# A change to a kernel

A Trainium2 kernel in raw Bass. Each change is traced through the code before it is run; then its result is given, and at the end why.

## The inputs

From the reference program:

~~~python
kernel_name = 'mk_cond_seq_d1_seqx_r2_45b632'
~~~

The reference program's inputs, by name, type and shape:

~~~text
x: float32 [2, 2048, 512]
cond_1024: float32 [2, 512]
L0_cond_Wqkv: float32 [512, 1536]
L0_cond_Wproj: float32 [512, 512]
L0_cond_bproj: float32 [512]
L0_cond_W1: float32 [512, 2048]
L0_cond_b1: float32 [2048]
L0_cond_W2: float32 [2048, 512]
L0_cond_b2: float32 [512]
L0_cond_g1: float32 [512]
L0_cond_be1: float32 [512]
L0_cond_g2: float32 [512]
L0_cond_be2: float32 [512]
L0_cond_Wada: float32 [512, 3072]
L0_cond_bada: float32 [3072]
~~~

## The kernel

This version passes the check below. Parts that the changes do not touch are left out, as marked.

~~~python
from contextlib import ExitStack
import concourse.bass as bass
from concourse import mybir
F32 = mybir.dt.float32
F32R = mybir.dt.float32r
BF16 = mybir.dt.bfloat16
ACT = mybir.ActivationFunctionType
ALU = mybir.AluOpType
AX = mybir.AxisListType
P = 128
BATCH, SEQ, D = 2, 2048, 512
HEADS, HD = 16, 32
# ... lines 13 to 16 left out
CH = 512
NCH = TOK // CH
TT = CH // P
GH = P // HD
NG = BATCH * HEADS // GH
KEYT = SEQ // P
QC = SEQ // CH
# ... lines 24 to 34 left out
def await_count(eng, carrier, sem, value):
    eng.wait_ge(sem, value)
    eng.sem_inc(carrier, 1)
class Common:
    def __init__(self, nc, ctx):
        def sb(name, shape, dt=F32):
            return ctx.enter_context(nc.sbuf_tensor(name, shape, dt))
        def dram(name, shape):
            return nc.dram_tensor(name, shape, F32, kind="Internal").ap()
# ... lines 44 to 57 left out
def wave(eng, body, chunks, peel=2):
# ... lines 59 to 69 left out
def phase_qkv(nc, K, x, cond, wada, bada, vecs, wqkv):
    with ExitStack() as ctx:
        def sb(name, shape, dt=F32):
            return ctx.enter_context(nc.sbuf_tensor(name, shape, dt))
# ... lines 74 to 129 left out
        held = sem("a_wait_carrier")
        block = ctx.enter_context(nc.Block())
        def part(w):
            return slice(w * D, (w + 1) * D)
        @block.sync
        def _(sp):
            sp.dma_start(cnd[:, 0, :], cond).then_inc(v_loaded, 16)
            for at, v in vecs:
                n = v.shape[0] // P
                sp.dma_start(vrow[at:at + n, :], v.rearrange("(t p) -> t p", p=P)).then_inc(v_loaded, 16)
# ... lines 140 to 144 left out
            for w in range(3):
                if w == 1:
                    sp.wait_ge(w_loaded[0], 16)
                sp.dma_start(w_raw[:, :, part(w)], wqkv[:, part(w)].rearrange("(t p) n -> p t n", p=P)).then_inc(w_loaded[w], 16)
            load_x(1, 1)
            with nc.sync.Fori(1, NCH // 2) as i:
                for u in range(2):
                    n = 2 * i + u
                    await_count(sp, held, x_free, n - 1)
                    load_x(n, u)
        @block.gpsimd
        def _(pool):
# ... lines 157 to 165 left out
            nc.gpsimd.tensor_tensor(w_lo[:, :, part(1)], w_raw[:, :, part(1)], raw(w_hi[:, :, part(1)]), ALU.subtract).then_inc(w_split[1], 1)
        @block.scalar
        def _(act):
# ... lines 169 to 172 left out
            for w in range(3):
                act.wait_ge(w_loaded[w], 16)
                nc.scalar.activation(w_hi[:, :, part(w)], w_raw[:, :, part(w)], ACT.Copy).then_inc(w_hi_ready, 1)
# ... lines 176 to 178 left out
            def body(n, u, more):
                if more:
                    std(n + 1)
                for j in range(2 * KT):
                    act.wait_ge(acc_ready, NT * n + j + 1 + 1)
                    nc.scalar.activation(st_hi[:, j // KT, j % KT, :], acc[j % 4][:, :], ACT.Copy).then_inc(hi_ready, 1)
                    if j == KT:
                        store_qk(n, 0)
                store_qk(n, 1)
                act.wait_ge(v_ready, n + 1)
                act.dma_start(K.v[bass.ds(n * CH, CH), :].rearrange("(t p) d -> p t d", p=P),
                              st_v[:, :, :]).then_inc(v_stored, 16)
                for half in range(2):
                    act.wait_ge(qk_stored[half], 32 * (n + 1))
                act.wait_ge(v_stored, 16 * (n + 1))
# ... lines 194 to 200 left out
        def _(dve):
# ... lines 202 to 206 left out
            dve.sem_inc(tp_free, 2)
            dve.sem_inc(acc_free, 4)
# ... lines 209 to 211 left out
            nc.vector.tensor_tensor(cnd[:, 2, :], cnd[:, 1, :], cnd[:, 0, :], ALU.mult).then_inc(silu_r, 1)
# ... lines 213 to 217 left out
            def norm(n, u):
                at = [0]
                def lk(ins):
                    at[0] += 1
                    ins.then_inc(chain, 1)
                    dve.wait_ge(chain, n * CHAINS + at[0])
# ... lines 224 to 227 left out
                dve.sem_inc(held, 1)
# ... lines 229 to 231 left out
                nc.vector.tensor_scalar(ve[:, :], mv[:, :, 1], EPS, None, ALU.add).then_inc(var_ready, 1)
# ... lines 233 to 235 left out
                for t in range(TT):
                    nc.vector.tensor_scalar(xn[:, t, :], xs[:, u, t, :], mv[:, t, 0:1], rstd[:, t:t + 1],
                                            ALU.subtract, ALU.mult).then_inc(xn_ready, 1)
                dve.wait_ge(xn_ready, TT * (n + 1))
                dve.sem_inc(x_free, 1)
            def modulate(n, u, t):
                b = n // (NCH // BATCH)
                dve.wait_ge(tp_ready, n * KT + t + 1 + 1)
                nc.vector.tensor_scalar(y32[:, t % 2, :], tp[t % 2][:, :], aff(b, 0, t), aff(b, 1, t),
                                        ALU.mult, ALU.add).then_inc(tp_free, 1)
# ... lines 246 to 254 left out
            def body(n, u, more):
                if more:
                    norm(n + 1, 1 - u)
                    dve.wait_ge(acc_ready, NT * n + 1)
                for j in range(NT):
                    if more and 0 <= j - AHEAD < KT:
                        modulate(n + 1, 1 - u, j - AHEAD)
                    if j < 2 * KT:
                        dve.wait_ge(hi_ready, 2 * KT * n + j + 1)
                        nc.vector.tensor_tensor(st_lo[:, j // KT, j % KT, :], acc[j % 4][:, :],
                                                raw(st_hi[:, j // KT, j % KT, :]), ALU.subtract).then_inc(acc_free, 1)
                    else:
                        dve.wait_ge(acc_ready, NT * n + j + 1 + 1)
                        ins = nc.vector.tensor_copy(st_v[:, j - 2 * KT, :], acc[j % 4][:, :])
                        ins.then_inc(acc_free, 1)
                dve.wait_ge(acc_free, NT * (n + 1) + 4)
                dve.sem_inc(v_ready, 1)
            def w_low(w):
                dve.wait_ge(w_hi_ready, w + 1)
                nc.vector.tensor_tensor(w_lo[:, :, part(w)], w_raw[:, :, part(w)], raw(w_hi[:, :, part(w)]), ALU.subtract).then_inc(w_split[w], 1)
# ... lines 275 to 290 left out
        def _(pe):
# ... lines 292 to 307 left out
            pe.sem_inc(tp_ready, 1)
            pe.sem_inc(acc_ready, 1)
            def turn(n, t):
                pe.wait_ge(tp_free, n * KT + t + 1)
                if t == 0:
                    pe.wait_ge(xn_ready, TT * (n + 1))
                for s in range(TT):
                    ins = nc.tensor.transpose(tp[t % 2][:, s * P:(s + 1) * P], xn[:, s, t * P:(t + 1) * P], K.ident[:, :])
                ins.then_inc(tp_ready, 1)
            def body(n, u, more):
                pe.wait_ge(xm_ready, 2 * KT * (n + 1))
                for j in range(NT):
                    if more and 0 <= j - AHEAD < KT:
                        turn(n + 1, j - AHEAD)
                    pe.wait_ge(acc_free, NT * n + j + 1)
                    if j % KT == 0:
                        pe.wait_ge(w_split[j // KT], 1)
                    for t in range(KT):
                        if j < 2 * KT:
                            cols = slice(j * P, (j + 1) * P)
                            ops = terms(w_hi[:, t, cols], w_lo[:, t, cols], xm_hi[:, u, t, :], xm_lo[:, u, t, :])
                        else:
                            cols = slice((j - 2 * KT) * P, (j - 2 * KT + 1) * P)
                            ops = terms(xm_hi[:, u, t, cols], xm_lo[:, u, t, cols], w_hi[:, t, 2 * D:], w_lo[:, t, 2 * D:])
                        for k, (a, b) in enumerate(ops):
                            ins = nc.tensor.matmul(acc[j % 4][:, :], a, b, start=(t == 0 and k == 0),
                                                   stop=(t == KT - 1 and k == 2))
                    ins.then_inc(acc_ready, 1)
            for t in range(KT):
# ... lines 337 to 343 stand in the diff
        self.NS = len(self.steps)
        self.NB = self.NS // 2
        self.last = [self.steps.index((pos, (c + 1) * TT - 1)) for pos, c in enumerate(self.order)]
        self.last_block = [s // 2 for s in self.last]
        LATER = 3
        self.batch = [[(pos, h, t, kc, min(CH, (c * TT + t + 1) * P - kc * CH))
# ... lines 350 to 363 stand in the diff
            if kt not in pooled:
                self.released.append(done)
            elif kt == pooled[0]:
                self.released.append(done + 1)
            else:
                done += 1
                self.adds.append(s)
                self.released.append(done)
# ... lines 372 to 391 stand in the diff
    def first_direct(self, s):
        pos, _ = self.steps[s]
        return self.direct(s) and not any(self.direct(r) for r in range(s) if self.steps[r][0] == pos)
    def diagonal(self, s):
        pos, kt = self.steps[s]
        return kt >= self.order[pos] * TT
    def mid(self, s):
        pos, kt = self.steps[s]
        return max(0, kt - self.order[pos] * TT) * P
# ... lines 401 to 416 stand in the diff
    L = Plan()
    ROWS, MROWS = 3 * HD, 3 * HD + 2
    BUF = 5
    RING = 3
# ... lines 421 to 427 stand in the diff
    with ExitStack() as ctx:
        def sb(name, shape, dt=F32):
            return ctx.enter_context(nc.sbuf_tensor(name, shape, dt))
# ... lines 431 to 434 left out
        k_st = sb("k_st", [P, 2, GH, SEQ], F32R)
        q_st = sb("q_st", [P, 2, GH, CH], F32R)
        qx_st = sb("qx_st", [P, 2, GH, CH], F32R)
        v_sb = sb("v_sb", [P, 2, KEYT, P])
        prob = sb("prob", [P, BUF, GH, CH])
        psum_k = sb("psum_k", [P, 2, GH, CH])
        o_raw = sb("o_raw", [P, 2, CH])
# ... lines 442 to 448 stand in the diff
        part = sb("part", [P, 2, MROW, QC])
        mcol = sb("mcol", [P, 2, MROW])
        m_hi = sb("m_hi", [MROW, 2, P], F32R)
        m_lo = sb("m_lo", [MROW, 2, P], F32R)
        st = [pb(f"st{i}", [P, CH]) for i in range(RING)]
        mx = [pb(f"mx{i}", [P, CH]) for i in range(RING)]
        o_ps = pb("o_ps", [P, CH])
        r_ps = pb("r_ps", [P, CH])
        ring = mx + st
        ones_ready = sem("b_ones_ready")
        k_loaded = [[sem(f"b_k_loaded{u}{kc}") for kc in range(QC)] for u in range(2)]
# ... lines 460 to 464 left out
        mx_ready = sem("b_mx_ready")
        mx_free = sem("b_mx_free")
# ... lines 467 to 471 left out
        pool_added = sem("b_pool_added")
        r_ready = sem("b_r_ready")
        r_taken = sem("b_r_taken")
        r_inverted = sem("b_r_inverted")
        r_spread = sem("b_r_spread")
        o_copied = sem("b_o_copied")
        o_done = sem("b_o_done")
        o_stored = [sem(f"b_o_stored{u}") for u in range(2)]
        o_sb_free = sem("b_o_sb_free")
# ... lines 481 to 483 left out
        held = sem("b_wait_carrier")
        held_dve = sem("b_dve_wait_carrier")
# ... lines 486 to 489 left out
        def exp_count(g, tiles):
            return GH * L.NS * g + tiles + 1
        def pv_count(g, steps):
            return L.NS * g + steps + BUF
        def add_count(g, n):
            return L.NA * g + n + L.NA
        def mask_count(g, n):
            return L.ND * g + n
        def item_count(g, n):
# ... lines 499 to 512 stand in the diff
                return g // (HEADS // GH), g % (HEADS // GH)
            def load_k(g, u, kc):
                b, gg = place(g)
                cols = slice(kc * CH, (kc + 1) * CH)
                for row, hl in enumerate((0, 1, 0)):
# ... lines 518 to 520 left out
            def load_queries(g, pos, dst, loaded):
# ... lines 522 to 532 left out
            def store_m_load_q(g, pos):
                load_queries(g, pos, q_st, q_loaded)
                await_count(sp, held, m_ready, 2 * (QC * g + pos + 1))
                for hl, t in enumerate((m_hi, m_lo)):
                    sp.dma_start(K.m[pos, hl, :].rearrange("(r n) -> r n", n=P), raw(t[:, pos % 2, :])).then_inc(m_stored, 16)
                await_count(sp, held, m_stored, 32 * (QC * g + pos + 1) + 64)
# ... lines 539 to 545 stand in the diff
                await_count(sp, held, o_done, QC * g + pos + 1 + 2)
                c = L.order[pos]
                sp.dma_start(K.o[bass.ds(g, 1), :, c * CH:(c + 1) * CH].rearrange("g r n -> (g r) n"),
                             o_sb[:, pos % 2, :]).then_inc(o_stored[pos % 2], 16)
            def stored_o(g, pos):
                await_count(sp, held, o_stored[pos % 2], 16 * (2 * g + pos // 2 + 1))
                sp.sem_inc(o_sb_free, 1)
            sp.sem_inc(m_stored, 64)
            load_qx(0, 0)
            for kc in range(QC)[::-1]:
                load_k(0, 0, kc)
            load_qx(0, 1)
            load_v(0, 0)
# ... lines 559 to 565 stand in the diff
                        load_k(g + 1, 1 - u, kc)
                    await_count(sp, held, pv_done, pv_count(g, 0))
                    load_v(g + 1, 1 - u)
                jobs_done(g, 1)
                load_qx(g, 3)
                store_m_load_q(g, 1)
                jobs_done(g, 2)
                if more:
# ... lines 574 to 597 stand in the diff
            nc.gpsimd.memset(raw(k_st[ROWS:MROWS, :, :, :]), 1.0).then_inc(ones_ready, 1)
            pool.sem_inc(pool_added, L.NA)
            def select(g, s):
                n, m = L.selects.index(s), L.mid(s)
                await_count(pool, held_pool, exp_done, exp_count(g, GH * (s + 1)))
                tri = prob[:, s % BUF, :, m:m + P]
                nc.gpsimd.affine_select(out=tri, in_=tri, compare_op=ALU.is_ge, fill=0.0, base=0,
                                        pattern=[[0, GH], [1, P]], channel_multiplier=-1).then_inc(masked, 1)
# ... lines 606 to 623 stand in the diff
                    if s - 1 in L.adds:
                        add(g, s - 1)
            per_group(nc.gpsimd, body)
        @block.scalar
        def _(act):
            act.sem_inc(exp_done, 1)
            act.sem_inc(o_done, 2)
            act.sem_inc(o_copied, 1)
            def exps(g, s):
                m = L.mid(s)
                act.wait_ge(pv_done, pv_count(g, s + 1 - BUF))
                n = L.released[s - BUF] if s >= BUF else L.released[s - BUF] - L.NA
                act.wait_ge(pool_added, add_count(g, n))
                for h in range(GH):
                    n = GH * s + h
                    act.wait_ge(st_ready, st_count(g, n + 1))
                    nc.scalar.activation(prob[:, s % BUF, h, m:], st[n % RING][:, m:], ACT.Exp, scale=SCALE).then_inc(exp_done, 1)
            def load_ada(n):
                act.dma_start(ada[:, n % 2, :, :], wada[:, (M0 + n * KT) * P:(M0 + (n + 1) * KT) * P]
                              .rearrange("(t p) n -> p t n", p=P)).then_inc(ada_loaded[n % 2], 16)
            def copy(g, pos):
# ... lines 645 to 651 stand in the diff
                            exps(g, s)
                        elif more:
                            exps(g + 1, s - L.NS)
                        if not more and s in LOAD_AT:
                            n = LOAD_AT.index(s) + 2
                            act.wait_ge(mod_ready, n - 1)
                            load_ada(n)
                    if b - 1 in L.last_block:
                        copy(g, L.last_block.index(b - 1))
# ... lines 661 to 663 left out
            exps(0, 1)
            per_group(nc.scalar, body)
        @block.vector
# ... lines 667 to 691 stand in the diff
                dve.wait_ge(m_ready, 2 * n + 1)
                nc.vector.scalar_tensor_tensor(out=m_lo[:, pos % 2, :], in0=m, scalar=-1.0, in1=raw(m_hi[:, pos % 2, :]),
# ... lines 694 to 732 stand in the diff
            links = [0]
            def link(ins):
                links[0] += 1
                ins.then_inc(chain, 1)
                dve.wait_ge(chain, links[0])
            for b in range(BATCH):
                link(nc.vector.tensor_tensor(K.mod[:, b, M0:M1], mod_ps[:, b, :], K.vcol[:, V_BADA + M0:V_BADA + M1], ALU.add))
                link(nc.vector.tensor_scalar(one_sc[:, b, :], K.mod[:, b, M_SCM:M_SCM + KT], 1.0, None, ALU.add))
                link(nc.vector.tensor_tensor(K.aff2[:, b, 0, :], one_sc[:, b, :], K.vcol[:, V_G2:V_G2 + KT], ALU.mult))
                link(nc.vector.tensor_tensor(K.aff2[:, b, 1, :], one_sc[:, b, :], K.vcol[:, V_BE2:V_BE2 + KT], ALU.mult))
                link(nc.vector.tensor_tensor(K.aff2[:, b, 1, :], K.aff2[:, b, 1, :], K.mod[:, b, M_SHM:M_SHM + KT], ALU.add))
        @block.tensor
        def _(pe):
# ... lines 746 to 752 stand in the diff
                    pe.wait_ge(mcol_ready, QC * g + it + 1)
                    nc.tensor.transpose(out[0:MROW, 0:P], mcol[:, it % 2, :], K.ident[:, :]).then_inc(mx_ready, 1)
                    return
                pos, h, t, kc, w = it
                if it is L.batch[pos][0]:
                    pe.wait_ge(qx_loaded[pos % 2], 48 * (2 * g + pos // 2 + 1))
                if pos == 0 and h == t == 0:
# ... lines 760 to 768 stand in the diff
                if kt == 0:
                    pe.wait_ge(q_loaded[pos % 2], 64 * (2 * g + pos // 2 + 1))
                for h in range(GH):
                    n = GH * s + h
                    pe.wait_ge(exp_done, exp_count(g, before(n)))
                    nc.tensor.matmul(st[n % RING][:, m:], k_st[0:MROWS, u, h, kt * P:(kt + 1) * P],
                                     q_st[0:MROWS, pos % 2, h, m:], start=True, stop=True).then_inc(st_ready, 1)
                    between(h)
            def product(g, u, s):
# ... lines 778 to 782 left out
                if kt == 0:
                    pe.wait_ge(o_copied, QC * g + pos + 1)
                pe.wait_ge(exp_done, exp_count(g, GH * (s + 1)))
                if L.diagonal(s):
                    pe.wait_ge(masked, mask_count(g, L.selects.index(s) + 1))
# ... lines 788 to 791 left out
                if L.direct(s):
                    opens = L.first_direct(s)
                    if opens:
                        pe.wait_ge(r_taken, QC * g + pos + 1)
# ... lines 796 to 801 left out
            def total(g, s, pos):
                if pos == QC - 1:
                    pe.wait_ge(pv_done, pv_count(g, s + 1))
                    pe.sem_inc(r_ready, 1)
                    return
                n = sum(r <= s for r in L.adds)
                pe.wait_ge(pool_added, add_count(g, n))
                for h in range(GH):
                    ins = nc.tensor.matmul(r_ps[h * HD:(h + 1) * HD, :], K.ones[:, 0:HD], psum_k[:, pos % 2, h, :],
                                           start=False, stop=True)
                ins.then_inc(r_ready, 1)
            def modulation(s):
                for n, at in enumerate(MOD_AT):
                    for j in range((s - at) * EACH, min((s - at + 1) * EACH, KT * KT)):
                        if j < 0:
                            continue
# ... lines 818 to 851 stand in the diff
def phase_project(nc, K, x, wproj, bproj):
    with ExitStack() as ctx:
        def sb(name, shape, dt=F32):
            return ctx.enter_context(nc.sbuf_tensor(name, shape, dt))
# ... lines 856 to 905 left out
        held = sem("c_wait_carrier")
        block = ctx.enter_context(nc.Block())
        @block.sync
        def _(sp):
# ... lines 910 to 917 left out
            def store_x2(n, u):
                await_count(sp, held, x2_ready, TT * (n + 1))
                sp.dma_start(K.x2[bass.ds(n * CH, CH), :].rearrange("(t p) d -> p t d", p=P), xs[:, u, :, :]).then_inc(x2_stored[u], 16)
            def body(n, u, left):
                if left > 2:
                    await_count(sp, held, lo_ready, KT * (n + 2))
                    load_o(n + 3, 1 - u)
                if left > 1:
                    await_count(sp, held, xn_ready, TT * (n + 1))
                    await_count(sp, held, x2_stored[u], 16 * (n // 2) + 16)
                    load_x(n + 2, u)
                if left:
                    store_x2(n + 1, 1 - u)
                await_count(sp, held, y_ready, KT * (n + 1) + 2)
                sp.dma_start(K.xm2[:, bass.ds(n * CH, CH)].rearrange("(t p) n -> p t n", p=P), y[:, u, :, :]).then_inc(y_stored[u], 16)
# ... lines 933 to 935 left out
            for u in range(2):
                sp.sem_inc(y_stored[u], 16)
            await_count(sp, held, lo_ready, KT)
# ... lines 939 to 945 left out
        def _(pool):
# ... lines 947 to 950 left out
            def add(n, u):
                pool.wait_ge(x_loaded[u], 16 * (n // 2) + 16)
                for t in range(TT):
                    pool.wait_ge(acc_free, TT * n + t + 1)
                    nc.gpsimd.tensor_tensor(xs[:, u, t, :], gated[:, t, :], xs[:, u, t, :], ALU.add).then_inc(x2_ready, 1)
            def body(n, u, left):
                if left:
                    add(n + 1, 1 - u)
                if left > 2:
                    low(n + 3, 1 - u)
# ... lines 961 to 966 left out
        def _(act):
# ... lines 968 to 977 left out
            def body(n, u, left):
                if left > 2:
                    act.wait_ge(acc_ready, TT * (n + 2))
                    high(n + 3, 1 - u)
                if left:
                    std(n + 1)
# ... lines 984 to 990 left out
        def _(dve):
# ... lines 992 to 997 left out
            for which, m in enumerate((M_GTA, M_GTM)):
                for b in range(BATCH):
                    for t in range(KT):
                        if n >= 2:
                            dve.wait_ge(gate_ready, n - 1)
                        nc.vector.tensor_scalar(diag[:, n % 2, :], K.ident[:, :], K.mod[:, b, m + t:m + t + 1], None,
                                                ALU.mult).then_inc(diag_ready, 1)
# ... lines 1005 to 1013 left out
            dve.sem_inc(y_ready, 2)
# ... lines 1015 to 1019 left out
            def gating(n, u):
                for t in range(TT):
                    dve.wait_ge(acc_ready, TT * n + t + 1)
                    nc.vector.tensor_tensor(gated[:, t, :], acc[t][:, :], of_batch(n, gate, 0, None, slice(None)),
                                            ALU.mult).then_inc(acc_free, 1)
            def norm(n, u):
                at = [0]
                def lk(ins):
                    at[0] += 1
                    ins.then_inc(chain, 1)
                    dve.wait_ge(chain, n * CHAINS + base + at[0])
# ... lines 1031 to 1034 left out
                dve.sem_inc(held, 1)
# ... lines 1036 to 1038 left out
                nc.vector.tensor_scalar(ve[:, :], mv[:, :, 1], EPS, None, ALU.add).then_inc(var_ready, 1)
                dve.wait_ge(sd_ready, n + 1)
                newton_rstd(nc, dve, lk, ve[:, :], sd[:, :], rstd[:, :], tmp[:, :])
                for t in range(TT):
                    nc.vector.tensor_scalar(xn[:, t, :], xs[:, u, t, :], mv[:, t, 0:1], rstd[:, t:t + 1],
                                            ALU.subtract, ALU.mult).then_inc(xn_ready, 1)
            def modulate(n, u):
                dve.wait_ge(y_stored[u], 16 * (n // 2) + 16)
                for t in range(KT):
                    dve.wait_ge(tp_ready, n * KT + t + 1)
                    nc.vector.tensor_scalar(y[:, u, t, :], tp[t % 2][:, :], of_batch(n, K.aff2, None, 0, slice(t, t + 1)),
                                            of_batch(n, K.aff2, None, 1, slice(t, t + 1)), ALU.mult, ALU.add).then_inc(y_ready, 1)
            def body(n, u, left):
                if left:
                    dve.wait_ge(x2_ready, TT * (n + 1))
                    gating(n + 1, 1 - u)
                modulate(n, u)
                if left:
                    norm(n + 1, 1 - u)
# ... lines 1058 to 1061 left out
        def _(pe):
# ... lines 1063 to 1078 left out
            def turn(n, t):
                pe.wait_ge(y_ready, n * KT + t + 1)
                if t == 0:
                    pe.wait_ge(xn_ready, TT * (n + 1))
                for s in range(TT):
                    ins = nc.tensor.transpose(tp[t % 2][:, s * P:(s + 1) * P], xn[:, s, t * P:(t + 1) * P], K.ident[:, :])
                ins.then_inc(tp_ready, 1)
            def body(n, u, left):
                for s in range(TT):
                    for t in range(2 * s, min(2 * s + 2, KT)):
                        turn(n, t)
                    if left > 1:
                        pe.wait_ge(acc_free, TT * (n + 1) + s + 1)
                        project(n + 2, u, s)
# ... lines 1093 to 1098 left out
def phase_mlp(nc, K, w1, w2, b2, out):
    with ExitStack() as ctx:
        def sb(name, shape, dt=F32):
            return ctx.enter_context(nc.sbuf_tensor(name, shape, dt))
# ... lines 1103 to 1106 left out
        PIECE = CH
# ... lines 1108 to 1149 left out
        held = sem("m_wait_carrier")
# ... lines 1151 to 1157 left out
        def _(sp):
            def load_piece(i):
                k, half = i // 4, i % 2 * 2 * P
                src = w1[half:half + 2 * P, k * PIECE:(k + 1) * PIECE] if i % 4 < 2 else \
                    w2[k * CH + half:k * CH + half + 2 * P, :]
                sp.dma_start(staged(i), src.rearrange("(t p) n -> p t n", p=P)).then_inc(w_loaded[i % 2], 16)
# ... lines 1164 to 1171 left out
            for i in range(2, 4 * NP):
                await_count(sp, held, w_split, i - 1)
                load_piece(i)
            await_count(sp, held, w_split, 4 * NP)
            load_x(0)
            def body(n, more):
                if more:
                    await_count(sp, held, xm_split, KT * (n + 1))
                    load_xm(n + 1)
                await_count(sp, held, out_ready, TT * (n + 1))
                sp.dma_start(out[bass.ds(n * CH, CH), :].rearrange("(t p) d -> p t d", p=P), xs[:, :, :]).then_inc(out_stored, 16)
                await_count(sp, held, out_stored, 16 * (n + 1))
                if more:
                    load_x(n + 1)
# ... lines 1186 to 1189 left out
        def _(pool):
            pass
        @block.scalar
        def _(act):
# ... lines 1194 to 1227 left out
        def _(dve):
# ... lines 1229 to 1239 left out
            def finish(n, gate, gated_bias):
                dve.wait_ge(x_loaded, 16 * (n + 1))
                for s in range(TT):
                    nc.vector.tensor_tensor(xs[:, s, :], gated_bias, xs[:, s, :], ALU.add).then_inc(x_ready, 1)
                dve.wait_ge(x_ready, TT * (n + 1))
                for s in range(TT):
                    dve.wait_ge(acc_ready, TT * n + s + 1)
                    nc.vector.tensor_tensor(gated[:, 0, :], acc[s][:, :], gate, ALU.mult).then_inc(acc_free, 1)
                    dve.wait_ge(acc_free, TT * n + s + 1 + TT)
                    nc.vector.tensor_tensor(xs[:, s, :], gated[:, 0, :], xs[:, s, :], ALU.add).then_inc(out_ready, 1)
# ... lines 1250 to 1258 left out
            dve.sem_inc(hid_free, 4)
            dve.sem_inc(g_ready, 2)
            dve.wait_ge(rows_ready, 1)
            for b in range(BATCH):
                nc.vector.tensor_tensor(gbias[:, b, :], acc[0][:, :], K.gate[:, 1, b, :], ALU.mult).then_inc(gbias_ready, 1)
            dve.wait_ge(gbias_ready, BATCH)
            dve.sem_inc(acc_free, TT)
# ... lines 1266 to 1281 left out
        def _(pe):
            pe.sem_inc(used, 4)
# ... lines 1284 to 1286 left out
            def multiply(n, j):
# ... lines 1288 to 1301 left out
                else:
                    pe.wait_ge(acc_ready, TT * (n + 1))
                    pe.sem_inc(used, 1)
# ... lines 1305 to 1339 left out
def kernel(**inputs):
# ... lines 1341 to 1346 left out
    for name in _INS:
        a = _np.ascontiguousarray(inputs[name])
        arrays[f"in_{name}_dram"] = a
        args.append(nc.dram_tensor(f"in_{name}_dram", a.shape, _mybir.dt.from_np(a.dtype), kind="ExternalInput").ap())
    for i, (shape, dtype) in enumerate(_OUTS):
        dt = _mybir.dt.from_np(_np.dtype(dtype))
        args.append(nc.dram_tensor(f"out_{i}_dram", shape, dt, kind="ExternalOutput").ap())
# ... lines 1354 to 1356 left out
~~~

## The check

Each version is built for the chip and then run in the instruction-level simulator with its race detector on. The run must end, and the outputs must be finite and agree with the reference within bounds. A version can fail by a data race, a semaphore race, a deadlock, NaN or inf, wrong values, a read of memory that it has not written, or a refusal by the build. The simulator fills memory that was never written with NaN and refuses most reads of bytes that still belong to an earlier tile.

## Change 1, to the kernel above

~~~diff
--- before.py
+++ after.py
@@ -337,7 +337,7 @@
                 turn(0, t)
             wave(nc.tensor, body, NCH)
 class Plan:
-    POOLED = {3: (0, 1, 2, 4, 5, 6, 7, 9, 10, 11, 12), 2: (0, 1, 2, 4, 5, 6, 7, 8), 1: (0, 1, 2, 4), 0: ()}
+    POOLED = {3: (0, 1, 2, 4, 5, 6, 8, 9, 10, 12), 2: (0, 1, 2, 4, 5, 6, 8, 9), 1: (0, 1, 2, 4), 0: ()}
     def __init__(self):
         self.order = list(range(QC))[::-1]
         self.steps = [(pos, kt) for pos, c in enumerate(self.order) for kt in range((c + 1) * TT)]
@@ -350,14 +350,13 @@
                        for kc in range(c + 1)[::-1] for h in range(GH) for t in range(TT)]
                       for pos, c in enumerate(self.order)]
         self.opening = self.batch[0] + [0]
-        self.items = []
+        work = []
         for pos in (*range(1, QC), 0):
-            start = len(self.items)
-            self.items += self.batch[pos]
+            start = len(work)
+            work += self.batch[pos]
             if pos != 1:
-                self.items.insert(start + (LATER if pos else 0), (pos or QC) - 1)
-        self.items.append(0)
-        self.NI = len(self.items)
+                work.insert(start + (LATER if pos else 0), (pos or QC) - 1)
+        work.append(0)
         self.adds, self.released, done = [], [], 0
         for s, (pos, kt) in enumerate(self.steps):
             pooled = self.POOLED[self.order[pos]]
@@ -372,20 +371,37 @@
         self.NA = done
         self.selects = [s for s in range(self.NS) if self.diagonal(s)]
         self.ND = len(self.selects)
-        weight = [GH * max(self.width(s) / 2.4 + 13, 200) + 1.7 * self.width(s) for s in range(self.NS)]
-        FROM, TO = 2, self.NS - 6
-        span = sum(weight[FROM:TO])
-        price = [200 if isinstance(it, int) else it[4] + 70 for it in self.items]
-        total, spent, at, passed = sum(price), 0, 0, 0
-        self.items_at = [[] for _ in self.steps]
-        for s in range(FROM, TO):
-            passed += weight[s]
-            while at < self.NI - 1 and (spent + price[at] / 2) * span <= passed * total:
-                self.items_at[s].append(at)
+        FROM = -3
+        price = [300 if isinstance(it, int) else it[4] + 70 for it in work]
+        weight = {b: self.load(b) for b in range(1, self.NB + 1)}
+        span, total, spent, at, passed = sum(weight.values()), sum(price), 0, 0, 0
+        self.items, self.items_at = [], {b: [] for b in weight}
+        for t in range(FROM, FROM + self.NB):
+            b = t if t >= 1 else t + self.NB
+            passed += weight[b]
+            while at < len(work) and ((spent + price[at] / 2) * span <= passed * total or t == FROM + self.NB - 1):
+                self.items_at[b].append((t < 1, len(self.items)))
+                self.items.append(work[at])
                 spent += price[at]
                 at += 1
-        self.items_at[TO - 1] += range(at, self.NI - 1)
-        self.items_at[TO].append(self.NI - 1)
+            if self.normed(b) is not None:
+                self.items_at[b].append((t < 1, len(self.items)))
+                self.items.append(("norm", self.normed(b)))
+        self.NI = len(self.items)
+        assert self.NI % 3 == 0
+        self.readied = [0]
+        for it in self.items:
+            self.readied.append(self.readied[-1] + (not self.norm(it)))
+        self.NR = self.readied[-1]
+    def load(self, b):
+        own = [s % self.NS for s in (2 * b, 2 * b + 1)]
+        ns = sum(GH * max(self.width(s) / 2.4 + 13, 200) for s in own)
+        ns += sum(1.67 * self.width(s) * (2 if self.direct(s) else 1) + 170 for s in (2 * b - 2, 2 * b - 1))
+        return ns + 870 * (b - 1 in self.last_block[:-1]) - 500 * (self.normed(b) is not None)
+    def normed(self, b):
+        return next((pos for pos in range(QC) if (self.last_block[pos] + 1) % self.NB + 1 == b), None)
+    def norm(self, it):
+        return not isinstance(it, int) and it[0] == "norm"
     def direct(self, s):
         pos, kt = self.steps[s]
         return kt not in self.POOLED[self.order[pos]]
@@ -401,16 +417,16 @@
     def width(self, s):
         return CH - self.mid(s)
     def slot(self, rank, count):
-        return rank * GH // count
-    def stream(self, s, more):
-        if s >= self.NS:
-            return []
-        return [i for i in self.items_at[s] if more or self.group(0, i) == 0]
+        return rank * 2 * GH // count
+    def stream(self, b, more):
+        return [(d, i) for d, i in self.items_at[b] if more or (d == 0 and i < self.own())]
     def own_until(self):
-        return max(s for s in range(self.NS) if self.stream(s, False))
+        return max(b for b in self.items_at if self.stream(b, False))
     def group(self, g, i):
         it = self.items[i]
         return g + (1 if (it if isinstance(it, int) else it[0]) == 0 else 0)
+    def own(self):
+        return self.through(QC - 1) + 1
     def through(self, pos):
         return self.items.index(self.batch[pos][-1]) + 1
 def phase_attention(nc, K, wada):
@@ -421,7 +437,7 @@
     SQ = 32
     M0, M1 = M_GTA, M_GTM + KT
     EACH = 6
-    first = L.own_until() + 1
+    first = 2 * L.own_until() + 2
     MOD_AT = tuple(first + 3 * n for n in range(4))
     LOAD_AT = (MOD_AT[0] + 3, MOD_AT[1] + 3)
     MROW = GH * TT
@@ -442,7 +458,6 @@
         o_sb = sb("o_sb", [P, 2, CH])
         r_turn = sb("r_turn", [P, CH // SQ, SQ])
         r_inv = sb("r_inv", [P, CH // SQ, 1])
-        r_wide = sb("r_wide", [P, CH])
         unused = sb("unused", [P, 2 * RING, CH], BF16)
         one_sc = sb("b_one_sc", [P, BATCH, KT])
         ada = sb("ada2", [P, 2, KT, KT * P])
@@ -499,14 +514,16 @@
             return len(L.opening) + L.NI * g + n
         def r_count(g, n):
             return QC * g + n + 2
+        def ready_count(g, n):
+            return len(L.opening) + L.NR * g + L.readied[n]
         def before(i):
             return max(0, i - RING + 1)
         def per_group(eng, body):
+            body(0, 0, False, True)
             with eng.Fori(0, NG // 2 - 1) as i:
-                for u in range(2):
-                    body(2 * i + u, u, True)
-            body(NG - 2, 0, True)
-            body(NG - 1, 1, False)
+                body(2 * i + 1, 1, True, True)
+                body(2 * i + 2, 0, True, True)
+            body(NG - 1, 1, True, False)
         @block.sync
         def _(sp):
             def place(g):
@@ -539,7 +556,7 @@
                 sp.dma_start(raw(q_st[ROWS:MROWS, pos % 2, :, :]),
                              K.m[pos, :, :].rearrange("a (h n) -> a h n", h=GH)).then_inc(q_loaded[pos % 2], 16)
             def jobs_done(g, pos):
-                await_count(sp, held, mx_ready, item_count(g, L.through(pos)))
+                await_count(sp, held, mx_ready, ready_count(g, L.through(pos)))
             def steps_done(g, pos):
                 await_count(sp, held, st_ready, st_count(g, GH * (L.last[pos] + 1)))
             def store_o(g, pos):
@@ -559,7 +576,9 @@
             await_count(sp, held, mx_ready, len(L.batch[0]))
             load_qx(0, 2)
             store_m_load_q(0, 0)
-            def body(g, u, more):
+            def body(g, u, after, more):
+                if after:
+                    last_o(g - 1)
                 if more:
                     await_count(sp, held, st_ready, st_count(g, 0))
                     for kc in range(QC)[::-1]:
@@ -574,24 +593,27 @@
                     load_qx(g + 1, 0)
                 steps_done(g, 0)
                 store_m_load_q(g, 2)
-                store_o(g, 0)
                 jobs_done(g, 3)
                 if more:
                     load_qx(g + 1, 1)
+                store_o(g, 0)
                 stored_o(g, 0)
                 steps_done(g, 1)
                 store_m_load_q(g, 3)
                 store_o(g, 1)
+                stored_o(g, 1)
                 if more:
                     jobs_done(g, 0)
                     load_qx(g + 1, 2)
                     steps_done(g, 2)
                     store_m_load_q(g + 1, 0)
-                stored_o(g, 1)
                 store_o(g, 2)
                 stored_o(g, 2)
-                store_o(g, 3)
-                stored_o(g, 3)
+                if not more:
+                    last_o(g)
+            def last_o(g):
+                store_o(g, QC - 1)
+                stored_o(g, QC - 1)
             per_group(nc.sync, body)
         @block.gpsimd
         def _(pool):
@@ -606,18 +628,19 @@
             def add(g, s):
                 n = L.adds.index(s)
                 pos, kt = L.steps[s]
-                dst = psum_k[:, pos % 2, :, :]
+                m = L.mid(s)
+                dst = psum_k[:, pos % 2, :, m:]
                 pool.wait_ge(exp_done, exp_count(g, GH * (s + 1)))
                 if L.diagonal(s):
                     pool.wait_ge(masked, mask_count(g, L.selects.index(s) + 1))
                 if kt == L.POOLED[L.order[pos]][1]:
                     pool.wait_ge(r_ready, r_count(g, 1 if pos == 2 else -1))
-                    src = prob[:, (s - 1) % BUF, :, :]
+                    src = prob[:, (s - 1) % BUF, :, m:]
                 else:
                     pool.wait_ge(pool_added, add_count(g, n))
                     src = dst
-                nc.gpsimd.tensor_tensor(dst, src, prob[:, s % BUF, :, :], ALU.add).then_inc(pool_added, 1)
-            def body(g, u, more):
+                nc.gpsimd.tensor_tensor(dst, src, prob[:, s % BUF, :, m:], ALU.add).then_inc(pool_added, 1)
+            def body(g, u, after, more):
                 for s in range(L.NS):
                     if s in L.selects:
                         select(g, s)
@@ -645,7 +668,7 @@
                 act.wait_ge(pv_done, pv_count(g, L.last[pos] + 1))
                 act.wait_ge(o_done, QC * g + pos + 1)
                 nc.scalar.activation(o_raw[:, pos % 2, :], o_ps[:, :], ACT.Copy).then_inc(o_copied, 1)
-            def body(g, u, more):
+            def body(g, u, after, more):
                 for b in range(1, L.NB + 1):
                     for s in (2 * b, 2 * b + 1):
                         if s < L.NS:
@@ -667,25 +690,25 @@
         def _(dve):
             dve.sem_inc(mx_free, 2)
             dve.sem_inc(r_taken, 1)
-            def item(g, pre, it, bank, spare):
+            def item(g, pre, ready, it, bank, spare):
                 if isinstance(it, int):
-                    return turn(g, pre, it, bank)
+                    return turn(g, ready, it, bank)
                 pos, h, t, kc, w = it
                 most = part[:, pos % 2, h * TT + t, kc:kc + 1]
                 if kc == L.order[pos]:
-                    await_count(dve, held_dve, mx_ready, pre + 1)
+                    await_count(dve, held_dve, mx_ready, ready + 1)
                     nc.vector.tensor_tensor_reduce(spare[:, 0:w], bank[:, 0:w], K.mask_row[:, CH - w:], 1.0, LOWEST,
                                                    ALU.add, ALU.max, most).then_inc(mx_free, 1)
                 else:
-                    dve.wait_ge(mx_ready, pre + 1)
+                    dve.wait_ge(mx_ready, ready + 1)
                     nc.vector.tensor_reduce(most, bank[:, 0:w], AX.X, ALU.max).then_inc(mx_free, 1)
                 if it is L.batch[pos][-1]:
                     dve.wait_ge(mx_free, pre + 1 + 2)
                     nc.vector.tensor_reduce(mcol[:, pos % 2, :], part[:, pos % 2, :, 0:L.order[pos] + 1],
                                             AX.X, ALU.max).then_inc(mcol_ready, 1)
-            def turn(g, pre, pos, bank):
+            def turn(g, ready, pos, bank):
                 n = QC * g + pos
-                dve.wait_ge(mx_ready, pre + 1)
+                dve.wait_ge(mx_ready, ready + 1)
                 dve.wait_ge(m_stored, 32 * n + 32)
                 m = bank[0:MROW, 0:P]
                 nc.vector.tensor_scalar(m_hi[:, pos % 2, :], m, -1.0, None, ALU.mult).then_inc(m_ready, 1)
@@ -694,39 +717,47 @@
                                                op0=ALU.mult, op1=ALU.subtract).then_inc(m_ready, 1)
                 dve.wait_ge(m_ready, 2 * n + 2)
                 dve.sem_inc(mx_free, 1)
-            def normal(g, pos, part):
+            def turn_sums(g, pos):
+                dve.wait_ge(r_ready, r_count(g, pos + 1))
+                nc.vector.transpose(r_turn[:, :, :].rearrange("p b i -> p (b i)"), r_ps[:, :]).then_inc(r_taken, 1)
+            def normalise(g, pos, bank):
                 n = QC * g + pos
-                if part == 0:
-                    dve.wait_ge(r_ready, r_count(g, pos + 1))
-                    nc.vector.transpose(r_turn[:, :, :].rearrange("p b i -> p (b i)"), r_ps[:, :]).then_inc(r_taken, 1)
-                elif part == 1:
-                    dve.wait_ge(r_taken, n + 2)
-                    nc.vector.reciprocal(r_inv[:, :, :], r_turn[:, :, 0:1]).then_inc(r_inverted, 1)
-                elif part == 2:
-                    dve.wait_ge(r_inverted, n + 1)
-                    nc.vector.transpose(r_wide[:, :].rearrange("p (b i) -> p b i", i=SQ),
-                                        r_inv[:, :, :].broadcast_to([P, CH // SQ, SQ])).then_inc(r_spread, 1)
-                elif part == 3:
-                    dve.wait_ge(r_spread, n + 1)
-                    dve.wait_ge(o_copied, n + 2)
-                    dve.wait_ge(o_sb_free, n + 1)
-                    nc.vector.tensor_tensor(o_sb[:, pos % 2, :], o_raw[:, pos % 2, :], r_wide[:, :],
-                                            ALU.mult).then_inc(o_done, 1)
-            def body(g, u, more):
+                dve.wait_ge(r_taken, n + 2)
+                nc.vector.reciprocal(r_inv[:, :, :], r_turn[:, :, 0:1]).then_inc(r_inverted, 1)
+                dve.wait_ge(r_inverted, n + 1)
+                nc.vector.transpose(bank[:, :].rearrange("p (b i) -> p b i", i=SQ),
+                                    r_inv[:, :, :].broadcast_to([P, CH // SQ, SQ])).then_inc(r_spread, 1)
+                dve.wait_ge(r_spread, n + 1)
+                dve.wait_ge(o_copied, n + 2)
+                dve.wait_ge(o_sb_free, n + 1)
+                nc.vector.tensor_tensor(o_sb[:, pos % 2, :], o_raw[:, pos % 2, :], bank[:, :], ALU.mult).then_inc(o_done, 1)
+                dve.wait_ge(o_done, n + 1 + 2)
+            def slot(g, d, i, pos_group):
+                it, pre, bank = L.items[i], item_count(g + d, i), mx[i % RING]
+                if not L.norm(it):
+                    return item(L.group(g + d, i), pre, ready_count(g + d, i), it, bank, unused[:, i % RING, :])
+                dve.wait_ge(mx_free, pre + 2)
+                if pos_group is not None:
+                    normalise(pos_group, it[1], bank)
+                dve.sem_inc(mx_free, 1)
+            def body(g, u, after, more):
                 for b in range(1, L.NB + 1):
-                    items = L.stream(2 * b, more) + L.stream(2 * b + 1, more)
-                    ending = [p for p in range(QC - 1) if L.last_block[p] + 2 == b]
-                    for k in range(max(len(items), 6 if ending else 0)):
-                        if ending and k >= 2:
-                            normal(g, ending[0], k - 2)
-                        if k < len(items):
-                            i = items[k]
-                            item(L.group(g, i), item_count(g, i), L.items[i], mx[i % RING], unused[:, i % RING, :])
-                for k in range(4):
-                    normal(g, QC - 1, k)
+                    for d, i in L.stream(b, more):
+                        slot(g, d, i, g if b > 1 else g - 1 if after else None)
+                    if not more and b > 1 and L.normed(b) is not None:
+                        dve.wait_ge(mx_free, item_count(g, L.own()) + 2)
+                        normalise(g, L.normed(b), mx[1])
+                    if b - 1 in L.last_block:
+                        turn_sums(g, L.last_block.index(b - 1))
+                if not more:
+                    normalise(g, QC - 1, mx[1])
             dve.sem_inc(o_sb_free, 2)
             for j, it in enumerate(L.opening):
-                item(0, j, it, ring[j % len(ring)], unused[:, j % len(ring), :])
+                item(0, j, j, it, ring[j % len(ring)], unused[:, j % len(ring), :])
+            for b in range(1, L.NB + 1):
+                for d, i in L.stream(b, True):
+                    if d:
+                        slot(-1, d, i, None)
             per_group(nc.vector, body)
             dve.wait_ge(mod_ready, (M1 - M0) // KT)
             mod_ps = mx[0][:, 0:(M1 - M0) * BATCH].rearrange("p (m b) -> p b m", b=BATCH)
@@ -746,7 +777,7 @@
             pe.sem_inc(st_ready, 1)
             pe.sem_inc(pv_done, BUF)
             pe.sem_inc(r_ready, 2)
-            def item(g, u, pre, it, out, free):
+            def item(g, u, it, out, free):
                 if not isinstance(free, int) or free > 0:
                     pe.wait_ge(mx_free, free)
                 if isinstance(it, int):
@@ -760,9 +791,12 @@
                     pe.wait_ge(k_loaded[u][kc], 48 * (g // 2 + 1))
                 nc.tensor.matmul(out[:, 0:w], qx_st[0:ROWS, pos % 2, h, t * P:(t + 1) * P],
                                  k_st[0:ROWS, u, h, kc * CH:kc * CH + w], start=True, stop=True).then_inc(mx_ready, 1)
-            def stream_item(g, u, i):
-                mine = L.group(0, i) == 0
-                item(L.group(g, i), u if mine else 1 - u, item_count(g, i), L.items[i], mx[i % RING], item_count(g, before(i)) + 2)
+            def stream_items(g, u, b, more, at):
+                found = L.stream(b, more)
+                for rank, (d, i) in enumerate(found):
+                    if L.slot(rank, len(found)) in at and not L.norm(L.items[i]):
+                        turned = (d + L.group(0, i)) % 2
+                        item(L.group(g + d, i), 1 - u if turned else u, L.items[i], mx[i % RING], item_count(g + d, i))
             def scores(g, u, s, between=lambda h: None):
                 pos, kt = L.steps[s]
                 m = L.mid(s)
@@ -818,34 +852,36 @@
                         if j == 0:
                             pe.wait_ge(ada_loaded[n % 2], 16 * (n // 2 + 1))
                         if n == j == 0:
-                            pe.wait_ge(mx_free, item_count(NG - 1, L.through(QC - 1) + 1) + 2)
+                            pe.wait_ge(mx_free, item_count(NG - 1, L.own()) + 2)
                         m, t = j // KT, j % KT
                         ins = nc.tensor.matmul(mx[0][:, (n * KT + m) * BATCH:(n * KT + m + 1) * BATCH],
                                                ada[:, n % 2, t, m * P:(m + 1) * P], K.cond_t[:, t, :],
                                                start=(t == 0), stop=(t == KT - 1))
                         if j == KT * KT - 1:
                             ins.then_inc(mod_ready, 1)
-            def body(g, u, more):
+            def body(g, u, after, more):
                 for b in range(1, L.NB + 1):
-                    for s in (2 * b, 2 * b + 1):
-                        items = L.stream(s, more)
+                    for e in range(2):
+                        s = 2 * b + e
                         def between(h):
-                            for rank, i in enumerate(items):
-                                if L.slot(rank, len(items)) == h:
-                                    stream_item(g, u, i)
+                            stream_items(g, u, b, more, (GH * e + h,))
                         if s < L.NS:
                             scores(g, u, s, between)
                         elif more:
-                            scores(g + 1, 1 - u, s - L.NS)
+                            scores(g + 1, 1 - u, s - L.NS, between)
                     for s in (2 * b - 2, 2 * b - 1):
                         product(g, u, s)
                     if not more:
                         for s in (2 * b, 2 * b + 1):
                             modulation(s)
             for j, it in enumerate(L.opening):
-                item(0, 0, j, it, ring[j % len(ring)], (j - len(ring) + 1 + 2) * (j >= len(ring)))
+                item(0, 0, it, ring[j % len(ring)], (j - len(ring) + 1 + 2) * (j >= len(ring)))
             pe.wait_ge(mx_free, len(L.opening) + 2)
             pe.wait_ge(ones_ready, 1)
+            early = [(i, it) for i, it in enumerate(L.items) if any((True, i) in found for found in L.items_at.values())]
+            for i, it in early:
+                if not L.norm(it):
+                    item(0, 0, it, mx[i % RING], item_count(0, i))
             scores(0, 0, 0)
             scores(0, 0, 1)
             per_group(nc.tensor, body)
~~~

### Trace

1. The hunks, in order.
- `POOLED`: the key tiles summed by Pool in `psum_k`, against those sent directly to `r_ps`.
- `Plan.__init__`: `work`, price, weight, `items`, `items_at` keyed by block with a flag for early items, `("norm", pos)` items, `readied`, `NR`; new `load`, `normed`, `norm`.
- `slot`, `stream`, `own_until`, `own`, `MOD_AT`: distribution within a block.
- `r_wide` removed; an `mx` bank takes its place.
- `ready_count`, `per_group`: `mx_ready` counts; group 0 peeled.
- SP: `last_o` deferred; `load_qx(g + 1, 1)` and `stored_o(g, 1)` moved.
- Pool: `add` on columns `m:`.
- DVE: `turn_sums`, `normalise`, `slot`, prologue for early items.
- PE: `stream_items`, early prologue, `mx_free` bound of the modulation.

2. The plan. Steps 16+12+8+4 give NS = 40, NB = 20, `last` = 15, 27, 35, 39, `last_block` = 7, 13, 17, 19. Batches hold 64, 48, 32, 16 items. `work` has 48 + 33 + 17 + 65 + 1 = 164 entries. `normed(b)` hits at b = 9, 15, 19, 1 for pos 0, 1, 2, 3, so NI = 168, divisible by 3, and NR = 164. The assert holds, and `mx[i % RING]` continues across groups.

3. Where do the items fall? `load(b)` sums to about 81,900 and the prices to 82,032. The trip order is b = 17, 18, 19, 20 (flag True), then 1 to 16. Passed weight after b17 is about 4078, which takes 11 items; b18 takes 9, b19 takes 7 and then norm pos 2, b20 takes 6. So 33 items of batch 1 and one norm are early. After b7 passed is about 45,350, after b8 49,650. Batch 3 ends at price 47,256 and turn 3 at 47,556: both in b8.

4. Could a norm item stand between batch 3's last item and turn 3, so that `own()` cuts the turn off? Norms are appended only at the ends of b19, b1, b9, b15. In b8 there is none. Batch 3's last is index 99 (97 plus two norms), `through(3)` = 100, `own()` = 101, and turn 3 is index 100, included. `own_until()` = 8. The b9 norm has an index above 101, so the last group does not normalise pos 0 twice; `if not more and b > 1` does it once, after `item_count(g, L.own()) + 2`, all of whose frees come by b8. Closed.

5. `mx_free`. With N the absolute item index, PE waits `item_count(g + d, i)` = N, meaning 2 + (N - 2) frees, that is item N - 3 freed. Item 3 of group 0: waits 68, 66 frees, opening's 65 plus item 0. A norm slot waits `pre + 2`, all earlier frees, uses the bank, waits `o_done`, then `sem_inc(mx_free, 1)`. PE's next writer of the bank, N + 3, needs N + 1 frees, so the norm's own. The first banks follow `pe.wait_ge(mx_free, len(L.opening) + 2)` on the opening. No two engines meet in a bank.

6. `mx_ready`. PE skips norms; DVE waits `ready_count(g + d, i) + 1` with `readied[i]` counting the non-norm items before i. Group step NR = 164 equals PE's increments per group. SP's `jobs_done` uses the same count at `through(pos)`. Equal on all three engines.

7. Groups. `per_group`: 0, then i = 0..2 giving 1 to 6, then 7. Parities 0, (1, 0)x3, 1 match g. Early item in group g: `L.group(g + d, i)` = g + 1, `turned` = 1, side `1 - u`. A pos 0 item with d = 0: also `1 - u`. Batch 0 of g + 1 waits for all `k_loaded` before the early batch 1 items at b17. In the prologue, `slot(-1, d, i, None)` gives group 0, matching `item_count(0, i)` on PE.

8. `qx_st`. Slot 1: batch 1 of g + 1 at b17 needs `load_qx(g + 1, 1)`, issued after `jobs_done(g, 3)` at b8, before SP's wait for `o_done` at b9. `load_qx(g, 3)` follows `jobs_done(g, 1)`. Slot 0: `load_qx(g + 1, 0)` after batch 2, `load_qx(g + 1, 2)` after `jobs_done(g, 0)`. No read of overwritten queries.

9. `k_st[1 - u]` is overwritten after `st_count(g, 0)`, all scores of g - 1 (b19). Items of group g - 1 ended in b8 of g - 1, earlier on PE, whose matmuls complete in order as the Trainium skill states for TensorE. Items in b17 to b20 of g - 1 belong to g, on the other side.

10. `part[:, 1]` and `mcol[:, 1]`: early pos 1 writes follow pos 3's reduction in b8, and turn 3's `mx_ready` wait follows PE's transpose, which waited `mcol_ready`. Ordered.

11. Is there a wait cycle through `o_sb_free`? It starts at 2. `normalise(g, 0)` needs 4g+1: `stored_o(g-1, 2)`, after b19's normalise. `normalise(g, 1)` needs 4g+2: `last_o(g-1)`, after b1's. `normalise(g, 2)` needs 4g+3: `stored_o(g, 0)`. `normalise(g, 3)` needs 4g+4: `stored_o(g, 1)`, now placed before the `jobs_done(g, 0)` block. All are earlier.

12. `o_raw`: `copy(g, pos)` waits 4g+pos+1 with 2 preset, so the normalise of two positions before. Copy 0 at b8 needs (g-1, 2), b19; copy 1 at b14 needs (g-1, 3), b1; copies 2 and 3 need b9 and b15. `r_turn`: `turn_sums` runs in b8, 14, 18, 20 and `normalise` in b9, 15, 19, next b1, each ending in an `o_done` wait, so never overwritten early. PE's first direct product of the next position waits `r_taken`; for s36 4g+4, reached at the end of b18, before b19's products.

13. Does `turn_sums` stall PE? DVE waits `r_ready` after b18's items; PE's b18 total needs only exps up to 35, masks, adds. PE's b19 items come later. No cycle.

14. SP's m stores: `turn` n needs `m_stored` 32n+32, with 64 preset the store of n - 2. Turn (g, 3) in b8 needs (g, 1), stored before SP's first late wait. Turn (g+1, 0) in b16 needs (g, 2), stored after step 15 of the group. Turn (g+1, 1) in the next b3 needs (g, 3), stored after step 27. `store_m_load_q(g + 1, 0)` precedes `store_o(g, 2)`, so b20's `scores(g + 1, 0)` is fed.

15. Pool. The only pooled tile with m > 0 is kt 9 of c = 2, s = 25, m = 128. `exps` writes only `m:`, `select` covers m to m+P, and `add` reads `m:` after `masked`; columns below m receive nothing, which is right for masked keys. Every non-empty list starts 0, 1, so `src` at s - 1 holds. The first add covers all columns. `NA` = 9+7+3 = 19 flows into all counts. First direct tiles are kt 3, 3, 3, 0, all of width 512, so the opening covers the bank. The product's matmul lines are left out.

16. Legality of `nc.vector.transpose(bank...)`: fp32 writes to PSUM by VectorE are allowed; the 4-byte rule holds. The following multiply has one PSUM input, `bank`, and `o_raw` in SBUF. The Trainium skill on VectorE lists SBUF as the transpose's destination, in a comparison of paths, without stating a refusal of PSUM. Some build risk remains. The read of `bank` follows `r_spread`.

17. Modulation: `first` = 18, `MOD_AT` 18, 21, 24, 27, `LOAD_AT` 21, 24. ACT at s = 21 waits `mod_ready` 1, made by PE at s = 20 of the same block, needing exps only up to 19. It writes `mx[0]` after 101 own items; DVE's late `normalise` uses `mx[1]`. Different banks.

18. No fault was found. The riskiest new access is the spread reciprocal written into `mx[i % RING]`; the line `dve.wait_ge(o_done, n + 1 + 2)` before `dve.sem_inc(mx_free, 1)` closes it against PE's next matmul. The residual doubt is a builder rule on the transpose's destination. The forecast is a pass.

Verdict before the run: it passes the check (chance of passing: 83 in 100).

### Result

The version passed the check. It also gave the right result on a Trainium2 chip.

## Why change 1 passed

A near version deadlocked:

~~~text
DeadlockException: Deadlock detected!
simulate(): machine quiescent with 41 timeline(s) still parked — deadlock:
  core 0 I-14094: parked on SemWait { wait: SyncWait { sync_type: semaphore, id: 159, ant_name: Some("b_r_taken"), wait_mode: sem_ge_imm, wait_value: Some(31), wait_reg: None }, receive_overhead_ns: 29 }
  core 0 I-2673: parked on SemWait { wait: SyncWait { sync_type: semaphore, id: 163, ant_name: Some("b_o_done"), wait_mode: sem_ge_imm, wait_value: Some(31), wait_reg: None }, receive_overhead_ns: 0 }
[cut]
~~~

From that version to this one:

~~~diff
--- before.py
+++ after.py
@@ -420,7 +420,7 @@
         return rank * 2 * GH // count
     def stream(self, b, more):
-        return [(d, i) for d, i in self.items_at[b] if more or (d == 0 and self.group(0, i) == 0)]
+        return [(d, i) for d, i in self.items_at[b] if more or (d == 0 and i < self.own())]
     def own_until(self):
-        return max(b for b in self.items_at if any(not self.norm(self.items[i]) for d, i in self.stream(b, False)))
+        return max(b for b in self.items_at if self.stream(b, False))
     def group(self, g, i):
         it = self.items[i]
@@ -629,5 +629,6 @@
                 n = L.adds.index(s)
                 pos, kt = L.steps[s]
-                dst = psum_k[:, pos % 2, :, :]
+                m = L.mid(s)
+                dst = psum_k[:, pos % 2, :, m:]
                 pool.wait_ge(exp_done, exp_count(g, GH * (s + 1)))
                 if L.diagonal(s):
@@ -635,9 +636,9 @@
                 if kt == L.POOLED[L.order[pos]][1]:
                     pool.wait_ge(r_ready, r_count(g, 1 if pos == 2 else -1))
-                    src = prob[:, (s - 1) % BUF, :, :]
+                    src = prob[:, (s - 1) % BUF, :, m:]
                 else:
                     pool.wait_ge(pool_added, add_count(g, n))
                     src = dst
-                nc.gpsimd.tensor_tensor(dst, src, prob[:, s % BUF, :, :], ALU.add).then_inc(pool_added, 1)
+                nc.gpsimd.tensor_tensor(dst, src, prob[:, s % BUF, :, m:], ALU.add).then_inc(pool_added, 1)
             def body(g, u, after, more):
                 for s in range(L.NS):
@@ -744,5 +745,5 @@
                     for d, i in L.stream(b, more):
                         slot(g, d, i, g if b > 1 else g - 1 if after else None)
-                    if not more and b > L.own_until() and L.normed(b) is not None:
+                    if not more and b > 1 and L.normed(b) is not None:
                         dve.wait_ge(mx_free, item_count(g, L.own()) + 2)
                         normalise(g, L.normed(b), mx[1])
~~~

The fragile place is the last group, where `more` is false and the next group's pos 0 items are not issued. `group` returns 0 for a `("norm", pos)` item, so the near version's `self.group(0, i) == 0` kept the b9 and b15 norms while dropping the pos 0 items before them. Turn 3 is index 100 and six pos 0 items follow it in b8. The b9 norm then waits in `slot` on `dve.wait_ge(mx_free, pre + 2)`, and `pre` counts those skipped items. No instruction supplies their frees.

DVE therefore never reaches `normalise(7, 0)`. With 2 preset and 28 normalisations, `b_o_done` stays at 30. The message's wait for 31 is likely SP's `store_o(7, 0)`. DVE does not reach `turn_sums(7, 1)` either, so `b_r_taken` stays at 30 and the wait for 31, PE's `QC * g + pos + 1` at pos 2, parks. The message does not print the DVE wait.

The passing line is `i < self.own()`, with own() = 101. It cuts both norms, and `if not more and b > 1` does them after `item_count(g, L.own()) + 2`, a count that is reached by b8. The deciding rule, that a wait needs increments some instruction issues, comes from code and message.

The trace in hindsight. The forecast was right. Step 4 decided it: it placed turn 3 at index 100, own() at 101 and the b9 norm beyond, so that the last group normalises pos 0 once on reachable frees. Two supporting clauses are too narrow. Step 17 says that PE's s = 20 modulation needs exps only up to 19, and step 13 says that the b18 total needs only exps up to 35. PE first issues that block's scores, whose `pe.wait_ge(exp_done, exp_count(g, before(n)))` reaches the first exp of s = 21 and of s = 37. Neither closes a cycle: ACT issues `exps(g, s)` for s = 21 before it waits for `mod_ready`, and those for s = 37 before the copy at the end of b18. The recount gives span about 81,905, prices 82,032, early items 11 + 9 + 7 + 6 = 33, and NA = 19. The result settles step 16's doubt: the VectorE transpose into a PSUM bank builds, and the chip result was right. Step 15 rested partly on the left-out product matmul lines. It also covers the near version's other difference, the full-width add at s = 25, which would take in stale columns below 128; the passing version adds only `m:`. No run isolates that effect (not run).

To carry over. When placeholder slots join a counted stream whose last group is truncated, check that the cut drops every slot whose wait counts skipped items, and that the dropped work is done once elsewhere on a reachable count.
